# Routing-table setup on the vector engine for a sorted, expert-grouped adapter kernel

A Trainium2 kernel in raw Bass, reviewed for correctness before it was run.

## The reference

~~~python
import numpy as np
import jax
import jax.numpy as jnp
def _softmax(x, axis=-1):
    return jax.nn.softmax(x, axis=axis)
def _gelu(x):
    return jax.nn.gelu(x, approximate=True)
def _silu(x):
    return jax.nn.silu(x)
def _sigmoid(x):
    return jax.nn.sigmoid(x)
def _layernorm(x, axis=-1, eps=1e-05):
    m = jnp.mean(x, axis=axis, keepdims=True)
    v = jnp.var(x, axis=axis, keepdims=True)
    return (x - m) / jnp.sqrt(v + eps)
def _scatter_add(tgt, idx, src, axis=0):
    return tgt.at[idx].add(src)
def _segment_sum(src, seg, n):
    return jax.ops.segment_sum(src, seg, n)
kernel_name = 'mk_cond_seq_d1_seqx_r4_557c2a'
def setup_inputs(seed: int=0):
    np.random.seed(seed)
    _w = jnp.asarray
    def _rec_inputs():
        import jax
        import jax.numpy as jnp
        _rk = jax.random.key(seed)
        x = -1.528e-05 + 0.9999 * jax.random.normal(jax.random.fold_in(_rk, 1), (64, 64, 512), jnp.float32)
        _lenS = 64 - jax.random.randint(jax.random.fold_in(_rk, 7), (64,), 0, max(1, 64 // 4) + 1, jnp.int32)
        _lenS2 = 64 - jax.random.randint(jax.random.fold_in(_rk, 8), (64,), 0, max(1, 64 // 4) + 1, jnp.int32)
        itok_B_1_2 = jax.random.randint(jax.random.fold_in(_rk, 11), (64,), 1, 3, jnp.int32)
        return (x, itok_B_1_2)
    x, itok_B_1_2 = _rec_inputs()
    def _L0_cond_setup():
        import jax, jax.numpy as jnp
        import numpy as np
        B, S, H = (8, 512, 512)
        BN = 256
        E = 3
        LN_EPS = 1e-05
        key = jax.random.key(seed)
        ks = jax.random.split(key, 8)
        stream = jax.random.randint(ks[0], (B,), 0, E, dtype=jnp.int32)
        hidden_states = jax.random.normal(ks[1], (B, S, H), dtype=jnp.float32)
        W_down = jax.random.normal(ks[2], (E, H, BN), dtype=jnp.float32) * 0.02
        b_down = jnp.zeros((E, BN), dtype=jnp.float32)
        W_up = jax.random.normal(ks[3], (E, BN, H), dtype=jnp.float32) * 0.02
        b_up = jnp.zeros((E, H), dtype=jnp.float32)
        ln_w = jnp.ones((E, H), dtype=jnp.float32)
        ln_b = jnp.zeros((E, H), dtype=jnp.float32)
        return {'stream': stream, 'hidden_states': hidden_states, 'W_down': W_down, 'b_down': b_down, 'W_up': W_up, 'b_up': b_up, 'ln_w': ln_w, 'ln_b': ln_b}
    _L0_cond_all = _L0_cond_setup()
    _L0_cond_in = {k: v for k, v in _L0_cond_all.items() if k in ('W_down', 'b_down', 'W_up', 'b_up', 'ln_w', 'ln_b')}
    del _L0_cond_all
    return {'x': x, 'itok_B_1_2': itok_B_1_2, 'L0_cond_W_down': _L0_cond_in['W_down'], 'L0_cond_b_down': _L0_cond_in['b_down'], 'L0_cond_W_up': _L0_cond_in['W_up'], 'L0_cond_b_up': _L0_cond_in['b_up'], 'L0_cond_ln_w': _L0_cond_in['ln_w'], 'L0_cond_ln_b': _L0_cond_in['ln_b']}
def reference(x, itok_B_1_2, L0_cond_W_down, L0_cond_b_down, L0_cond_W_up, L0_cond_b_up, L0_cond_ln_w, L0_cond_ln_b):
    import jax
    import jax.numpy as jnp
    def _L0_cond_ref(stream, hidden_states, W_down, b_down, W_up, b_up, ln_w, ln_b):
        import jax, jax.numpy as jnp
        import numpy as np
        B, S, H = (8, 512, 512)
        BN = 256
        E = 3
        LN_EPS = 1e-05
        Wd = W_down[stream]
        bd = b_down[stream]
        Wu = W_up[stream]
        bu = b_up[stream]
        g = ln_w[stream]
        b = ln_b[stream]
        residual = hidden_states
        h = jnp.einsum('bsh,bhk->bsk', hidden_states, Wd) + bd[:, None, :]
        h = jax.nn.gelu(h, approximate=False)
        h = jnp.einsum('bsk,bkh->bsh', h, Wu) + bu[:, None, :]
        h = residual + h
        mean = jnp.mean(h, axis=-1, keepdims=True)
        var = jnp.mean(jnp.square(h - mean), axis=-1, keepdims=True)
        h = (h - mean) * jax.lax.rsqrt(var + LN_EPS)
        return h * g[:, None, :] + b[:, None, :]
    x = _L0_cond_ref(itok_B_1_2, x, L0_cond_W_down, L0_cond_b_down, L0_cond_W_up, L0_cond_b_up, L0_cond_ln_w, L0_cond_ln_b)
    return x
_drawn_inputs = setup_inputs
def setup_inputs(seed=0):
    import zlib
    import numpy as np
    out = dict(_drawn_inputs(seed))
    spreads = {'L0_cond_b_down': (0.0, 0.413),
     'L0_cond_b_up': (0.0, 0.1),
     'L0_cond_ln_w': (1.0, 0.2),
     'L0_cond_ln_b': (0.0, 0.1)}
    factors = {}
    for name, (base, spread) in spreads.items():
        noise = np.random.default_rng([zlib.crc32(name.encode()), seed]).standard_normal(out[name].shape)
        drawn = base * np.exp(spread * noise) if base else spread * noise
        out[name] = jnp.asarray(drawn.astype(out[name].dtype))
    for name, factor in factors.items():
        out[name] = (out[name] * factor).astype(out[name].dtype)
    return out
~~~

## The kernel before

This version read memory that it had not written, or went out of bounds:

~~~text
RuntimeError: Attempt to read data for sbuf tensor io_table (id: 51) accessed memory that's partially uninitialized
~~~

~~~python
from contextlib import ExitStack
import concourse.bass as bass
from concourse import mybir
F32 = mybir.dt.float32
F32R = mybir.dt.float32r
I32 = mybir.dt.int32
ALU = mybir.AluOpType
ACT = mybir.ActivationFunctionType
P = 128
LN_EPS = 1e-5
def adapter_program(nc, x, itok, w_down, b_down, w_up, b_up, ln_w, ln_b, out):
    B, S, H = x.shape
    E, _, BN = w_down.shape
    assert 2 * S == P and H % P == 0 and BN % P == 0 and B & (B - 1) == 0
    assert E == 3
    KH = H // P
    KB = BN // P
    B_ROWS = E + E * H // BN
    TILES = (B + E - 1) // 2
    SLOTS = 2 * TILES
    RANGE = 1 << (E * B - 1).bit_length()
    assert RANGE * SLOTS < 2 ** 24
    TO_EVEN = 1.5 * 2 ** 24
    LAST = TILES - 2
    FAR = 8
    DEEP = 4
    PAR = 2
    UNROLL = FAR
    STORE_A_LAG = FAR + 8
    STORE_B_LAG = 6
    YBANKS = 4
    EARLY = 3
    WARM_UPS = 9, 3, 2
    with ExitStack() as ctx:
        def sb(name, shape, dt=F32):
            return ctx.enter_context(nc.sbuf_tensor(name, shape, dt))
        def ps(name, shape, dt=F32):
            return ctx.enter_context(nc.psum_tensor(name, shape, dt))
        def sem(name):
            return ctx.enter_context(nc.semaphore(name))
        ident = sb("ident", [P, P])
        half_neg = sb("half_neg", [P, 1])
        top_row = sb("top_row", [1, E], I32)
        ones = sb("ones", [P, P])
        biases = sb("biases", [P, BN])
        biases_hi = sb("biases_hi", [P, BN], F32R)
        biases_lo = sb("biases_lo", [P, BN], F32R)
        pick = sb("pick", [P, B_ROWS, P], F32R)
        gelu_junk = sb("gelu_junk", [P, 1])
        before = sb("before", [B, B])
        slot_row = sb("slot_row", [B, SLOTS])
        batch_col = sb("batch_col", [B, 1])
        wd = sb("wd", [P, E, KH, BN])
        wd_hi = sb("wd_hi", [P, E * KH * BN], F32R)
        wd_lo = sb("wd_lo", [P, E * KH * BN], F32R)
        wu = sb("wu", [P, E, KB, H])
        wu_hi = sb("wu_hi", [P, E * KB * H], F32R)
        wu_lo = sb("wu_lo", [P, E * KB * H], F32R)
        bd_rows = sb("bd_rows", [P, E * BN])
        bu_rows = sb("bu_rows", [P, E * H])
        lnw_rows = sb("lnw_rows", [P, E * H])
        lnb_rows = sb("lnb_rows", [P, E * H])
        itok_all_i = sb("itok_all_i", [B, B], I32)
        itok_all = sb("itok_all", [B, B])
        itok_own = sb("itok_own", [B, 1])
        own_only = sb("own_only", [B, B])
        same_before = sb("same_before", [B, B])
        rank = sb("rank", [B, 1])
        of_expert = sb("of_expert", [B, E - 1, B])
        count = sb("count", [B, E - 1])
        even_count = sb("even_count", [B, E - 1])
        behind = sb("behind", [B, E - 1])
        slots_before = sb("slots_before", [B, E - 1])
        ahead = sb("ahead", [B, 1])
        pos = sb("pos", [B, 1])
        code = sb("code", [B, 1])
        key_col = sb("key_col", [B, 1])
        onehot = sb("onehot", [B, SLOTS])
        zero_row = sb("zero_row", [1, SLOTS])
        key_filled = sb("key_filled", [1, 1 + SLOTS], I32)
        key_f = sb("key_f", [1, 1 + SLOTS])
        slot_batch = sb("slot_batch", [1, SLOTS], I32)
        slot_batch_f = sb("slot_batch_f", [1, SLOTS])
        slot_same = sb("slot_same", [1, SLOTS])
        slot_store = sb("slot_store", [1, SLOTS], I32)
        io_table = sb("io_table", [1, 3 * (TILES + STORE_A_LAG)], I32)
        tile_expert = sb("tile_expert", [1, TILES], I32)
        up_down = sb("up_down", [1, 2 * TILES], I32)
        x_sb = sb("x_sb", [P, FAR, H])
        xb = sb("xb", [P, DEEP, H])
        xT_hi = sb("xT_hi", [P, PAR, KH * P], F32R)
        xT_lo = sb("xT_lo", [P, PAR, KH * P], F32R)
        hb = sb("hb", [P, PAR, BN])
        g = sb("g", [P, PAR, BN])
        gT_hi = sb("gT_hi", [P, PAR, KB * P], F32R)
        gT_lo = sb("gT_lo", [P, PAR, KB * P], F32R)
        r_stats = sb("r_stats", [P, DEEP, 6])
        r_mv = sb("r_mv", [P, DEEP, 2])
        var_eps = sb("var_eps", [P, DEEP])
        rstd = sb("rstd", [P, DEEP])
        scaled = sb("scaled", [P, DEEP, H])
        normed = sb("normed", [P, PAR, H])
        res = sb("res", [P, FAR, H])
        xT_ps = [ps(f"xT_ps{i}", [P, KH * P]) for i in range(PAR)]
        hg_ps = [ps(f"hg_ps{i}", [P, 2 * BN]) for i in range(PAR)]
        h_ps = [hg[:, 0:BN] for hg in hg_ps]
        gT_ps = [hg[:, BN:2 * BN] for hg in hg_ps]
        y_ps = [ps(f"y_ps{i}", [P, H]) for i in range(YBANKS)]
        key_ps = hg_ps[1]
        bd_banks = [y_ps[E][:], hg_ps[0][:, 0:E * BN - H]]
        itok_in = sem("itok_in")
        wd_in = [sem(f"wd_in{e}") for e in range(E)]
        wu_in = [sem(f"wu_in{e}") for e in range(E)]
        biases_in = sem("biases_in")
        lnw_in = sem("lnw_in")
        lnb_in = sem("lnb_in")
        const_raw = sem("const_raw")
        const_ready = sem("const_ready")
        pick_ready = sem("pick_ready")
        ones_ready = sem("ones_ready")
        biases_clear = sem("biases_clear")
        biases_hi_ready = sem("biases_hi_ready")
        biases_lo_ready = sem("biases_lo_ready")
        sorting = sem("sorting")
        key_ready = sem("key_ready")
        slots_ready = sem("slots_ready")
        wd_hi_ready = sem("wd_hi_ready")
        wd_hi_last = sem("wd_hi_last")
        wu_hi_ready = sem("wu_hi_ready")
        wd_lo_ready = sem("wd_lo_ready")
        wu_lo_ready = sem("wu_lo_ready")
        x_in = [sem(f"x_in{i}") for i in range(FAR)]
        xT_ready = sem("xT_ready")
        xhi_ready = sem("xhi_ready")
        xlo_ready = sem("xlo_ready")
        h_ready = sem("h_ready")
        hb_ready = sem("hb_ready")
        g_ready = sem("g_ready")
        gT_ready = sem("gT_ready")
        ghi_ready = sem("ghi_ready")
        glo_ready = sem("glo_ready")
        y_ready = sem("y_ready")
        xb_ready = sem("xb_ready")
        up_spread = sem("up_spread")
        down_spread = sem("down_spread")
        bd_ready = sem("bd_ready")
        bu_ready = sem("bu_ready")
        seeded = sem("seeded")
        stats_ready = sem("stats_ready")
        mv_ready = sem("mv_ready")
        var_ready = sem("var_ready")
        rstd_ready = sem("rstd_ready")
        scaled_ready = sem("scaled_ready")
        normed_ready = sem("normed_ready")
        res_ready = sem("res_ready")
        last_ready = sem("last_ready")
        stored = [sem(f"stored{i}") for i in range(FAR)]
        def ds(start, n):
            return bass.ds(start, n)
        def expert_of(eng, t):
            return nc.values_load(tile_expert[0:1, ds(t, 1)], engines=[eng.engine], min_val=0, max_val=E - 1,
                                  skip_runtime_bounds_check_because="the sort clamps the experts")
        def landed_count(t, c):
            return 32 * (t // FAR + 1) if isinstance(t, int) else t * (32 // FAR) + 32 - (32 // FAR) * (c % FAR)
        def tiles(eng, step, first, last):
            whole = (last + 1 - first) // UNROLL
            with eng.Fori(0, whole) as k:
                for c in range(UNROLL):
                    step(k * UNROLL + (first + c), (first + c) % UNROLL)
            for t in range(first + whole * UNROLL, last + 1):
                step(t, t % UNROLL)
        def from_tile(t, n):
            return not isinstance(t, int) or t >= n
        def exists(t):
            return not isinstance(t, int) or 0 <= t < TILES
        def rows_of(vector, rows):
            flat = vector if len(vector.shape) == 1 else vector.rearrange("e n -> (e n)")
            return flat.rearrange("(a n) -> a n", a=1).broadcast_to([rows, flat.shape[0]])
        def load_w_down(eng, e):
            eng.dma_start(wd[:, e, :, :], w_down[e].rearrange("(c p) n -> p c n", p=P)).then_inc(wd_in[e], 16)
        def load_half(eng, c, half, batch):
            rows = x[ds(batch, 1), :, :].rearrange("a s h -> (a s) h")
            eng.dma_start(x_sb[half * S:(half + 1) * S, c % FAR, :], rows).then_inc(x_in[c % FAR], 16)
        def load_w_up(eng, slot, e):
            eng.dma_start(wu[:, slot, :, :], w_up[ds(e, 1), :, :].rearrange("a (c p) n -> p (a c) n", p=P)).then_inc(
                wu_in[slot], 16)
        def w_down_high(eng, e):
            copy = eng.copy if eng is nc.scalar else eng.tensor_copy
            eng.wait_ge(wd_in[e], 16)
            return copy(wd_hi[:, e * KH * BN:(e + 1) * KH * BN], wd[:, e, :, :].rearrange("p c n -> p (c n)"))
        def w_down_low(eng, e):
            part = slice(e * KH * BN, (e + 1) * KH * BN)
            return eng.tensor_tensor(wd_lo[:, part], wd[:, e, :, :].rearrange("p c n -> p (c n)"),
                                     wd_hi[:, part].bitcast(F32), ALU.subtract)
        def w_up_low(eng, e):
            part = slice(e * KB * H, (e + 1) * KB * H)
            return eng.tensor_tensor(wu_lo[:, part], wu[:, e, :, :].rearrange("p c n -> p (c n)"),
                                     wu_hi[:, part].bitcast(F32), ALU.subtract)
        block = ctx.enter_context(nc.Block())
        @block.sync
        def _(sp):
            sp.wait_ge(biases_clear, 1)
            sp.dma_start(biases[0:E, :], b_down).then_inc(biases_in, 16)
            sp.dma_start(biases[E:B_ROWS, :], b_up.rearrange("e (a n) -> (e a) n", n=BN)).then_inc(biases_in, 16)
            last_regs = [sp.alloc_register(f"last{i}") for i in range(2 * EARLY - 1)]
            io_regs = [sp.alloc_register(f"io{i}") for i in range(3)]
            def entries(t, first, n):
                sp.reg_load(io_regs[:n], io_table[0:1, ds(3 * t + first, n)])
                return [sp.snap(reg, min_val=0, max_val=B - 1) for reg in io_regs[:n]]
            def load(t, c, batches):
                if from_tile(t, FAR):
                    sp.wait_ge(xT_ready, t - FAR + 1)
                    sp.wait_ge(xb_ready, t - FAR + 1)
                for half in range(2):
                    load_half(sp, c, half, batches[half])
            def store(t, c, batch):
                if isinstance(t, int) and t >= LAST:
                    sp.wait_ge(last_ready, t - LAST + 1)
                else:
                    sp.wait_ge(res_ready, t + 1)
                sp.dma_start(out[ds(batch, 1), :, :].rearrange("a s h -> (a s) h"), res[0:S, c % FAR, :],
                             bounds_check="skip_entire_dma").then_inc(stored[c % FAR], 16)
            head_regs = [sp.alloc_register(f"head{i}") for i in range(4)]
            sp.wait_ge(slots_ready, 1)
            sp.reg_load(head_regs, io_table[0:1, 0:4])
            for t in range(2):
                load_half(sp, t, 0, sp.snap(head_regs[3 * t], min_val=0, max_val=B - 1))
            sp.wait_ge(slots_ready, 2)
            sp.reg_load(head_regs, io_table[0:1, 5:9])
            load_w_up(sp, 0, sp.snap(head_regs[0], min_val=0, max_val=E - 1))
            load(2, 2, [sp.snap(reg, min_val=0, max_val=B - 1) for reg in head_regs[1:3]])
            load_w_up(sp, 1, sp.snap(head_regs[3], min_val=0, max_val=E - 2) + 1)
            sp.dma_start(lnw_rows[:], rows_of(ln_w, P)).then_inc(lnw_in, 16)
            sp.reg_load(head_regs[:3], io_table[0:1, 9:12])
            load(3, 3, [sp.snap(reg, min_val=0, max_val=B - 1) for reg in head_regs[:2]])
            load_w_up(sp, 2, sp.snap(head_regs[2], min_val=0, max_val=E - 3) + 2)
            sp.dma_start(lnb_rows[:], rows_of(ln_b, P)).then_inc(lnb_in, 16)
            load(4, 4, entries(4, 0, 2))
            for t in range(5, STORE_A_LAG):
                load(t, t, entries(t, 0, 2))
            sp.wait_ge(slots_ready, 3)
            def body(t, c):
                batch_a, batch_b, out_a = entries(t, 0, 3)
                load(t, c, (batch_a, batch_b))
                store(t - STORE_A_LAG, c - STORE_A_LAG, out_a)
            tiles(sp, body, STORE_A_LAG, TILES - 1)
            sp.reg_load(last_regs, slot_store[0:1, SLOTS - 2 * EARLY:SLOTS - 1])
            for t in range(TILES - STORE_A_LAG, TILES - EARLY):
                store(t, t, *entries(t + STORE_A_LAG, 2, 1))
            for i in range(EARLY):
                t = TILES - EARLY + i
                store(t, t, sp.snap(last_regs[2 * i], min_val=0, max_val=B - 1))
            for i in range(FAR):
                sp.wait_ge(stored[i], 32 * len(range(i, TILES, FAR)))
        @block.gpsimd
        def _(pool):
            pool.memset(ident[:], 0.0).then_inc(const_raw, 1)
            pool.memset(before[:], 0.0).then_inc(const_raw, 1)
            pool.memset(half_neg[:], -0.5).then_inc(const_ready, 1)
            pool.iota(slot_row[:], pattern=[[1, SLOTS]], base=0, channel_multiplier=0,
                      allow_small_or_imprecise_dtypes=True).then_inc(const_ready, 1)
            pool.iota(batch_col[:], pattern=[[0, 1]], base=0, channel_multiplier=1,
                      allow_small_or_imprecise_dtypes=True).then_inc(const_ready, 1)
            pool.iota(top_row[:], pattern=[[-1, E]], base=E - 1, channel_multiplier=0).then_inc(const_ready, 1)
            pool.wait_ge(const_raw, 2)
            pool.affine_select(out=before[:], in_=before[:], compare_op=ALU.is_ge, fill=1.0, base=0,
                               pattern=[[1, B]], channel_multiplier=-1).then_inc(const_ready, 1)
            pool.affine_select(out=ident[:], in_=ident[:], compare_op=ALU.not_equal, fill=1.0, base=0,
                               pattern=[[-1, P]], channel_multiplier=1).then_inc(const_ready, 1)
            pool.wait_ge(const_ready, 6)
            pool.tensor_copy(pick[:], ident[:, 0:B_ROWS].unsqueeze(2).broadcast_to([P, B_ROWS, P])).then_inc(
                pick_ready, 1)
            w_down_high(pool, E - 1).then_inc(wd_hi_last, 1)
            pool.wait_ge(slots_ready, 2)
            def add_bias(t, c):
                e = expert_of(pool, t)
                pool.wait_ge(x_in[c % FAR], landed_count(t, c))
                if from_tile(t, DEEP):
                    pool.wait_ge(seeded, t - DEEP + 1)
                pool.tensor_tensor(xb[:, c % DEEP, :], x_sb[:, c % FAR, :], bu_rows[:, ds(e * H, H)],
                                   ALU.add).then_inc(xb_ready, 1)
            def power(t, c):
                pool.wait_ge(var_ready, t + 1)
                pool.tensor_tensor(rstd[:, c % DEEP:c % DEEP + 1], var_eps[:, c % DEEP:c % DEEP + 1], half_neg[:],
                                   ALU.pow).then_inc(rstd_ready, 1)
            def shift(t, c):
                e = expert_of(pool, t)
                pool.wait_ge(normed_ready, t + 1)
                if from_tile(t, FAR):
                    pool.wait_ge(stored[c % FAR], landed_count(t - FAR, c))
                pool.tensor_tensor(res[:, c % FAR, :], normed[:, c % PAR, :], lnb_rows[:, ds(e * H, H)],
                                   ALU.add).then_inc(res_ready, 1)
            pool.wait_ge(bu_ready, E)
            for t in range(DEEP):
                add_bias(t, t)
            pool.wait_ge(lnb_in, 16)
            def body(t, c):
                if exists(t - 1):
                    shift(t - 1, c - 1)
                power(t, c)
                add_bias(t + DEEP, c + DEEP)
            for t in range(FAR + 1):
                body(t, t)
            tiles(pool, body, FAR + 1, TILES - 1 - DEEP)
            shift(LAST - 3, LAST - 3)
            power(LAST - 2, LAST - 2)
            power(LAST - 1, LAST - 1)
            shift(LAST - 2, LAST - 2)
            power(LAST, LAST)
            shift(LAST - 1, LAST - 1)
            power(LAST + 1, LAST + 1)
        @block.scalar
        def _(act):
            act.dma_start(itok_all_i[:], rows_of(itok, B)).then_inc(itok_in, 16)
            for e in range(E):
                load_w_down(act, e)
            act.wait_ge(const_ready, 1)
            act.activation(gelu_junk[:], half_neg[:], ACT.Gelu)
            def place(t):
                return nc.values_load(slot_store[0:1, ds(2 * t + 1, 1)], engines=[act.engine], min_val=0,
                                      max_val=B - 1,
                                      skip_runtime_bounds_check_because="the DMA skips what is beyond B - 1")
            def store(t, c, batch=None):
                if batch is None:
                    batch = place(t)
                if isinstance(t, int) and t >= LAST:
                    act.wait_ge(last_ready, t - LAST + 1)
                else:
                    act.wait_ge(res_ready, t + 1)
                act.dma_start(out[ds(batch, 1), :, :].rearrange("a s h -> (a s) h"), res[S:P, c % FAR, :],
                              bounds_check="skip_entire_dma").then_inc(stored[c % FAR], 16)
            def x_hi(t, c):
                act.wait_ge(xT_ready, t + 1)
                act.copy(xT_hi[:, c % PAR, :], xT_ps[c % PAR][:]).then_inc(xhi_ready, 1)
            def gelu(t, c):
                act.wait_ge(hb_ready, t + 1)
                act.activation(g[:, c % PAR, :], hb[:, c % PAR, :], ACT.Gelu).then_inc(g_ready, 1)
            def g_hi(t, c):
                act.wait_ge(gT_ready, t + 1)
                act.copy(gT_hi[:, c % PAR, :], gT_ps[c % PAR]).then_inc(ghi_ready, 1)
            def seed(t, c):
                act.wait_ge(xb_ready, t + 1)
                if from_tile(t, YBANKS):
                    act.wait_ge(scaled_ready, t - YBANKS + 1)
                act.copy(y_ps[c % YBANKS][:], xb[:, c % DEEP, :]).then_inc(seeded, 1)
            def rescale(t, c):
                act.wait_ge(scaled_ready, t + 1)
                act.wait_ge(rstd_ready, t + 1)
                if from_tile(t, PAR):
                    act.wait_ge(res_ready, t - PAR + 1)
                act.activation(normed[:, c % PAR, :], scaled[:, c % DEEP, :], ACT.Copy,
                               scale=rstd[:, c % DEEP:c % DEEP + 1]).then_inc(normed_ready, 1)
            def wu_high(e):
                act.wait_ge(wu_in[e], 16)
                act.copy(wu_hi[:, e * KB * H:(e + 1) * KB * H],
                         wu[:, e, :, :].rearrange("p c n -> p (c n)")).then_inc(wu_hi_ready, 1)
            def keep_up_bias(e):
                act.wait_ge(up_spread, e + 1)
                act.copy(bu_rows[:, e * H:(e + 1) * H], y_ps[e][:]).then_inc(bu_ready, 1)
            head_regs = [act.alloc_register(f"act_head{i}") for i in range(4)]
            w_down_high(act, 0).then_inc(wd_hi_ready, 1)
            act.wait_ge(biases_in, 32)
            act.copy(biases_hi[:], biases[:]).then_inc(biases_hi_ready, 1)
            w_down_high(act, 1).then_inc(wd_hi_ready, 1)
            act.wait_ge(slots_ready, 1)
            act.reg_load(head_regs, io_table[0:1, 1:5])
            for t in range(2):
                load_half(act, t, 1, act.snap(head_regs[3 * t], min_val=0, max_val=B - 1))
            for e in range(E):
                keep_up_bias(e)
            x_hi(0, 0)
            x_hi(1, 1)
            wu_high(0)
            gelu(0, 0)
            g_hi(0, 0)
            seed(0, 0)
            x_hi(2, 2)
            wu_high(1)
            def body(t, c):
                seed(t, c)
                if from_tile(t, 2):
                    g_hi(t - 1, c - 1)
                if from_tile(t, STORE_B_LAG):
                    store(t - STORE_B_LAG, c - STORE_B_LAG)
                gelu(t, c)
                x_hi(t + 2, c + 2)
                if from_tile(t, 3):
                    rescale(t - 3, c - 3)
            body(1, 1)
            wu_high(2)
            for t in range(2, STORE_B_LAG):
                body(t, t)
            act.wait_ge(slots_ready, 3)
            for t in range(STORE_B_LAG, STORE_B_LAG + 2):
                body(t, t)
            tiles(act, body, STORE_B_LAG + 2, TILES - 3)
            last_places = [place(t) for t in range(TILES - EARLY, TILES)]
            last = TILES - 1
            g_hi(last - 2, last - 2)
            seed(last - 1, last - 1)
            gelu(last - 1, last - 1)
            rescale(last - 4, last - 4)
            store(last - 7, last - 7)
            g_hi(last - 1, last - 1)
            seed(last, last)
            gelu(last, last)
            rescale(last - 3, last - 3)
            store(last - 6, last - 6)
            g_hi(last, last)
            rescale(last - 2, last - 2)
            store(last - 5, last - 5)
            store(last - 4, last - 4)
            store(last - 3, last - 3)
            for t, batch in zip(range(TILES - EARLY, TILES), last_places):
                store(t, t, batch)
        @block.vector
        def _(dve):
            steps = [0]
            def link(ins):
                steps[0] += 1
                ins.then_inc(sorting, 1)
                dve.wait_ge(sorting, steps[0])
            dve.memset(ones[:], 1.0).then_inc(ones_ready, 1)
            dve.memset(biases[:], 0.0).then_inc(biases_clear, 1)
            dve.memset(key_filled[0:1, 0:1], -1)
            dve.memset(zero_row[:], 0.0)
            dve.wait_ge(const_ready, 6)
            dve.wait_ge(itok_in, 16)
            link(dve.tensor_scalar(itok_all[:], itok_all_i[:], 0.0, float(E - 1), ALU.max, ALU.min))
            dve.scalar_tensor_tensor(out=own_only[:], in0=itok_all[:], scalar=1.0, in1=ident[0:B, 0:B],
                                     op0=ALU.mult, op1=ALU.mult, accum_out=itok_own[:])
            for e in range(E - 1):
                last = dve.tensor_scalar(of_expert[:, e, :], itok_all[:], float(e), None, ALU.is_equal, ALU.add,
                                         accum_out=count[:, e:e + 1])
            link(last)
            for e in range(E - 1):
                dve.tensor_scalar(behind[:, e:e + 1], itok_own[:], float(e + 1), None, ALU.is_ge)
            dve.tensor_scalar(code[:], itok_own[:], float(B), batch_col[:], ALU.mult, ALU.add)
            link(dve.scalar_tensor_tensor(out=same_before[:], in0=itok_all[:], scalar=itok_own[:], in1=before[:],
                                          op0=ALU.is_equal, op1=ALU.mult, accum_out=rank[:]))
            link(dve.tensor_scalar(even_count[:], count[:], 0.5, TO_EVEN, ALU.add, ALU.add))
            link(dve.scalar_tensor_tensor(out=slots_before[:], in0=even_count[:], scalar=-TO_EVEN, in1=behind[:],
                                          op0=ALU.add, op1=ALU.mult, accum_out=ahead[:]))
            link(dve.tensor_tensor(pos[:], rank[:], ahead[:], ALU.add))
            dve.tensor_scalar(key_col[:], pos[:], float(RANGE), code[:], ALU.mult, ALU.add)
            dve.tensor_scalar(onehot[:], slot_row[:], pos[:], None, ALU.is_equal).then_inc(key_ready, 1)
            dve.wait_ge(key_ready, 2)
            link(dve.tensor_tensor_scan(key_filled[:, 1:1 + SLOTS], key_ps[0:1, 0:SLOTS], zero_row[:], 0.0,
                                        ALU.max, ALU.max))
            io_view = io_table[:].rearrange("p (t n) -> p t n", n=3)
            dve.tensor_scalar(io_view[:, 0:TILES, 0:2], key_filled[:, 1:1 + SLOTS].rearrange("p (t n) -> p t n", n=2),
                              B - 1, None, ALU.bitwise_and).then_inc(slots_ready, 1)
            first_expert = tile_expert[:, 0:1].broadcast_to([1, E])
            link(dve.tensor_scalar(tile_expert[:], key_filled[:, 1:1 + SLOTS:2], B.bit_length() - 1, RANGE // B - 1,
                                   ALU.logical_shift_right, ALU.bitwise_and))
            dve.tensor_tensor(io_view[:, 1:1 + E, 2], first_expert, top_row[:], ALU.min)
            pair_view = up_down[:].rearrange("p (t n) -> p t n", n=2)
            dve.tensor_tensor(pair_view[:, :, 0], tile_expert[:], tile_expert[:, 0:1].broadcast_to([1, TILES]),
                              ALU.subtract)
            dve.tensor_copy(pair_view[:, 0:TILES - 1, 1], tile_expert[:, 1:TILES]).then_inc(slots_ready, 1)
            dve.wait_ge(biases_hi_ready, 1)
            dve.tensor_tensor(biases_lo[:], biases[:], biases_hi[:].bitcast(F32), ALU.subtract).then_inc(
                biases_lo_ready, 1)
            near_regs = [dve.alloc_register(f"near{i}") for i in range(4)]
            def experts_near(t):
                dve.reg_load(near_regs, tile_expert[0:1, ds(t - 2, 4)])
                return [dve.snap(reg, min_val=0, max_val=E - 1) for reg in near_regs]
            def keep_down_bias(part):
                dve.wait_ge(down_spread, part + 1)
                n = bd_banks[part].shape[1]
                dve.tensor_copy(bd_rows[:, part * H:part * H + n], bd_banks[part]).then_inc(bd_ready, 1)
            for e in range(E - 1):
                dve.wait_ge(wd_hi_ready, e + 1)
                w_down_low(dve, e).then_inc(wd_lo_ready, 1)
            for part in range(len(bd_banks)):
                keep_down_bias(part)
            dve.wait_ge(wd_hi_last, 1)
            w_down_low(dve, E - 1).then_inc(wd_lo_ready, 1)
            dve.wait_ge(slots_ready, 2)
            def x_lo(t, c):
                dve.wait_ge(xhi_ready, t + 1)
                dve.tensor_tensor(xT_lo[:, c % PAR, :], xT_ps[c % PAR][:], xT_hi[:, c % PAR, :].bitcast(F32),
                                  ALU.subtract).then_inc(xlo_ready, 1)
            def down_bias(t, c, e=None):
                if e is None:
                    e = expert_of(dve, t)
                dve.wait_ge(h_ready, t + 1)
                dve.tensor_tensor(hb[:, c % PAR, :], h_ps[c % PAR], bd_rows[:, ds(e * BN, BN)],
                                  ALU.add).then_inc(hb_ready, 1)
            def g_lo(t, c):
                dve.wait_ge(ghi_ready, t + 1)
                dve.tensor_tensor(gT_lo[:, c % PAR, :], gT_ps[c % PAR], gT_hi[:, c % PAR, :].bitcast(F32),
                                  ALU.subtract).then_inc(glo_ready, 1)
            def stats(t, c):
                dve.wait_ge(y_ready, t + 1)
                dve.bn_stats(r_stats[:, c % DEEP, :], y_ps[c % YBANKS][:]).then_inc(stats_ready, 1)
            def mean_var(t, c):
                dve.bn_aggr(r_mv[:, c % DEEP, :], r_stats[:, c % DEEP, :]).then_inc(mv_ready, 1)
            def variance(t, c):
                dve.wait_ge(mv_ready, t + 1)
                dve.tensor_scalar(var_eps[:, c % DEEP:c % DEEP + 1], r_mv[:, c % DEEP, 1:2], LN_EPS, None,
                                  ALU.add).then_inc(var_ready, 1)
            def scale(t, c, e=None):
                if e is None:
                    e = expert_of(dve, t)
                if isinstance(t, int) and t == 0:
                    dve.wait_ge(lnw_in, 16)
                dve.wait_ge(mv_ready, t + 1)
                if from_tile(t, DEEP):
                    dve.wait_ge(normed_ready, t - DEEP + 1)
                dve.scalar_tensor_tensor(out=scaled[:, c % DEEP, :], in0=y_ps[c % YBANKS][:],
                                         scalar=r_mv[:, c % DEEP, 0:1], in1=lnw_rows[:, ds(e * H, H)],
                                         op0=ALU.subtract, op1=ALU.mult).then_inc(scaled_ready, 1)
            def shift_last(t, e):
                dve.wait_ge(scaled_ready, t + 1)
                dve.wait_ge(rstd_ready, t + 1)
                dve.wait_ge(stored[t % FAR], landed_count(t - FAR, t))
                dve.scalar_tensor_tensor(out=res[:, t % FAR, :], in0=scaled[:, t % DEEP, :],
                                         scalar=rstd[:, t % DEEP:t % DEEP + 1], in1=lnb_rows[:, ds(e * H, H)],
                                         op0=ALU.mult, op1=ALU.add).then_inc(last_ready, 1)
            def wu_low(e):
                dve.wait_ge(wu_hi_ready, e + 1)
                w_up_low(dve, e).then_inc(wu_lo_ready, 1)
            x_lo(0, 0)
            x_lo(1, 1)
            dve.wait_ge(bd_ready, len(bd_banks))
            down_bias(0, 0)
            wu_low(0)
            g_lo(0, 0)
            down_bias(1, 1)
            x_lo(2, 2)
            wu_low(1)
            def body(t, c):
                near = experts_near(t) if from_tile(t, 2) else [None] * 4
                if exists(t - 1):
                    stats(t - 1, c - 1)
                if exists(t):
                    g_lo(t, c)
                if exists(t - 1):
                    dve.wait_ge(stats_ready, t)
                if exists(t + 1):
                    down_bias(t + 1, c + 1, near[3])
                if exists(t - 1):
                    mean_var(t - 1, c - 1)
                if exists(t - 1):
                    variance(t - 1, c - 1)
                if exists(t + 2):
                    x_lo(t + 2, c + 2)
                if exists(t - 1):
                    scale(t - 1, c - 1, near[1])
                return near[3], near[2]
            body(1, 1)
            wu_low(2)
            body(2, 2)
            dve.tensor_copy(key_f[:], key_filled[:])
            link(dve.tensor_scalar(slot_batch[:], key_filled[:, 1:1 + SLOTS], B - 1, None, ALU.bitwise_and))
            link(dve.tensor_copy(slot_batch_f[:], slot_batch[:]))
            link(dve.tensor_tensor(slot_same[:], key_f[:, 1:1 + SLOTS], key_f[:, 0:SLOTS], ALU.is_equal))
            link(dve.scalar_tensor_tensor(out=slot_store[:], in0=slot_same[:], scalar=float(B), in1=slot_batch_f[:],
                                     op0=ALU.mult, op1=ALU.add))
            dve.tensor_copy(io_view[:, STORE_A_LAG:, 2], slot_store[:, 0:SLOTS:2]).then_inc(slots_ready, 1)
            for t in range(3, 6):
                body(t, t % UNROLL)
            tiles(dve, body, 6, TILES - 3)
            e_last = body(TILES - 2, TILES - 2)
            last = TILES - 1
            stats(last - 1, last - 1)
            g_lo(last, last)
            dve.wait_ge(stats_ready, last)
            mean_var(last - 1, last - 1)
            variance(last - 1, last - 1)
            scale(last - 1, last - 1, e_last[1])
            stats(last, last)
            dve.wait_ge(stats_ready, last + 1)
            mean_var(last, last)
            variance(last, last)
            scale(last, last, e_last[0])
            shift_last(last - 1, e_last[1])
            shift_last(last, e_last[0])
        @block.tensor
        def _(pe):
            def warm_up(times, bank):
                for _ in range(times):
                    pe.matmul(bank[:, 0:P], ones[:], ones[:], start=True, stop=True)
            pe.wait_ge(ones_ready, 1)
            warm_up(WARM_UPS[0], xT_ps[1])
            pe.wait_ge(key_ready, 1)
            pe.matmul(key_ps[0:1, 0:SLOTS], key_col[:], onehot[:], start=True, stop=True).then_inc(key_ready, 1)
            def spread_row(bank, n, row):
                for part in (biases_hi, biases_lo):
                    mm = pe.matmul(bank[:, n * BN:(n + 1) * BN], pick[:, row, :], part[:],
                                   start=(n == 0 and part is biases_hi), stop=(part is biases_lo), skip_group_check=True)
                return mm
            warm_up(WARM_UPS[1], xT_ps[1])
            pe.wait_ge(pick_ready, 1)
            pe.wait_ge(biases_lo_ready, 1)
            for e in range(E):
                spread_row(y_ps[e], 0, E + 2 * e)
                spread_row(y_ps[e], 1, E + 2 * e + 1).then_inc(up_spread, 1)
            spread_row(bd_banks[0], 0, 0)
            spread_row(bd_banks[0], 1, 1).then_inc(down_spread, 1)
            spread_row(bd_banks[1], 0, 2).then_inc(down_spread, 1)
            warm_up(WARM_UPS[2], xT_ps[1])
            expert_regs = [pe.alloc_register(f"expert{i}") for i in range(2)]
            def experts_from(t):
                pe.reg_load(expert_regs, up_down[0:1, ds(2 * t, 2)])
                return [pe.snap(reg, min_val=0, max_val=E - 1) for reg in expert_regs]
            def up_slot(t):
                pe.reg_load(expert_regs[:1], up_down[0:1, ds(2 * t, 1)])
                return pe.snap(expert_regs[0], min_val=0, max_val=E - 1)
            def transpose_x(t, c):
                pe.wait_ge(x_in[c % FAR], landed_count(t, c))
                for k in range(KH):
                    mm = pe.transpose(xT_ps[c % PAR][:, k * P:(k + 1) * P], x_sb[:, c % FAR, k * P:(k + 1) * P], ident[:])
                mm.then_inc(xT_ready, 1)
            def down(t, c, e):
                w0 = e * (KH * BN)
                pe.wait_ge(xhi_ready, t + 1)
                h = h_ps[c % PAR]
                for x_half, w_half in ((xT_hi, wd_hi), (xT_hi, wd_lo), (xT_lo, wd_hi)):
                    if isinstance(t, int) and t == 0 and w_half is wd_lo:
                        pe.wait_ge(wd_lo_ready, E)
                    if x_half is xT_lo:
                        pe.wait_ge(xlo_ready, t + 1)
                    for k in range(KH):
                        mm = pe.matmul(h, x_half[:, c % PAR, k * P:(k + 1) * P], w_half[:, ds(w0 + k * BN, BN)],
                                       start=(w_half is wd_hi and x_half is xT_hi and k == 0),
                                       stop=(x_half is xT_lo and k == KH - 1))
                mm.then_inc(h_ready, 1)
            def transpose_g(t, c):
                pe.wait_ge(g_ready, t + 1)
                for k in range(KB):
                    mm = pe.transpose(gT_ps[c % PAR][:, k * P:(k + 1) * P], g[:, c % PAR, k * P:(k + 1) * P], ident[:])
                mm.then_inc(gT_ready, 1)
            def up(t, c, e):
                w0 = e * (KB * H)
                pe.wait_ge(ghi_ready, t + 1)
                if isinstance(t, int) and t == 0:
                    pe.wait_ge(wu_hi_ready, 1)
                if isinstance(t, int) and t == 1:
                    pe.wait_ge(wu_hi_ready, 2)
                if isinstance(t, int) and t == 2:
                    pe.wait_ge(wu_hi_ready, 3)
                pe.wait_ge(seeded, t + 1)
                for n, (g_half, w_half) in enumerate(((gT_hi, wu_hi), (gT_hi, wu_lo), (gT_lo, wu_hi))):
                    if isinstance(t, int) and t == 0 and n == 1:
                        pe.wait_ge(wu_lo_ready, 1)
                    if isinstance(t, int) and t == 1 and n == 1:
                        pe.wait_ge(wu_lo_ready, 2)
                    if isinstance(t, int) and t == 2 and n == 1:
                        pe.wait_ge(wu_lo_ready, 3)
                    if g_half is gT_lo:
                        pe.wait_ge(glo_ready, t + 1)
                    for k in range(KB):
                        mm = pe.matmul(y_ps[c % YBANKS][:], g_half[:, c % PAR, k * P:(k + 1) * P],
                                       w_half[:, ds(w0 + k * H, H)], start=False,
                                       stop=(n == 2 and k == KB - 1), skip_group_check=True)
                mm.then_inc(y_ready, 1)
            pe.wait_ge(slots_ready, 2)
            transpose_x(0, 0)
            transpose_x(1, 1)
            pe.wait_ge(wd_hi_ready, E - 1)
            pe.wait_ge(wd_hi_last, 1)
            pe.wait_ge(bd_ready, len(bd_banks))
            down(0, 0, expert_of(pe, 0))
            e0, e1 = experts_from(0)
            down(1, 1, e1)
            transpose_g(0, 0)
            transpose_x(2, 2)
            up(0, 0, e0)
            transpose_x(3, 3)
            def body(t, c):
                e_up, e_down = experts_from(t)
                transpose_g(t, c)
                down(t + 1, c + 1, e_down)
                if exists(t + 3):
                    transpose_x(t + 3, c + 3)
                up(t, c, e_up)
            body(1, 1)
            body(2, 2)
            tiles(pe, body, 3, TILES - 4)
            body(TILES - 3, TILES - 3)
            body(TILES - 2, TILES - 2)
            e_up = up_slot(TILES - 1)
            transpose_g(TILES - 1, TILES - 1)
            up(TILES - 1, TILES - 1, e_up)
_INS = ['x', 'itok_B_1_2', 'L0_cond_W_down', 'L0_cond_b_down', 'L0_cond_W_up', 'L0_cond_b_up', 'L0_cond_ln_w',
        'L0_cond_ln_b']
def kernel(**inputs):
    import numpy as _np
    import concourse.bacc as _bacc
    from concourse import mybir as _mybir
    from concourse.bass_utils import run_bass_kernel_spmd as _run
    nc = _bacc.Bacc("TRN2", target_bir_lowering=False, num_devices=1)
    arrays, args = {}, []
    for name in _INS:
        a = _np.ascontiguousarray(inputs[name])
        arrays[f"in_{name}_dram"] = a
        args.append(nc.dram_tensor(f"in_{name}_dram", a.shape, _mybir.dt.from_np(a.dtype), kind="ExternalInput").ap())
    shape = inputs['x'].shape
    args.append(nc.dram_tensor("out_dram", shape, _mybir.dt.float32, kind="ExternalOutput").ap())
    adapter_program(nc, *args)
    r = _run(nc, [arrays], core_ids=[0])
    return r.results[0]["out_dram"]
~~~

## The change

The kernel sorts 64 sequences by expert and packs them two to a tile. It then pipelines down-projection, GELU, up-projection, residual and layer norm across all five engines. One interleaved table, `io_table`, gives the DMA queues each tile's two load indices, plus a third column holding early expert numbers and the lagged store indices. The change gives the third entry of the table's first row a defined value, so that the short multi-register loads at the head of the pipeline read only initialised words.

~~~diff
--- before.py
+++ after.py
@@ -422,8 +422,9 @@
                 dve.wait_ge(sorting, steps[0])
             dve.memset(ones[:], 1.0).then_inc(ones_ready, 1)
             dve.memset(biases[:], 0.0).then_inc(biases_clear, 1)
             dve.memset(key_filled[0:1, 0:1], -1)
+            dve.memset(io_table[0:1, 2:3], 0)
             dve.memset(zero_row[:], 0.0)
             dve.wait_ge(const_ready, 6)
             dve.wait_ge(itok_in, 16)
             link(dve.tensor_scalar(itok_all[:], itok_all_i[:], 0.0, float(E - 1), ALU.max, ALU.min))
~~~

## The check

The check is the build for the chip, then a run in the instruction-level simulator with its race detector on. The run must end, and the outputs must be finite and agree with the reference within bounds. The ways it can end:

A. it passes
B. a data race: two accesses to the same memory (SBUF, PSUM or DRAM) that nothing orders, a PSUM bank conflict among them
C. a semaphore race: a wait that different increments can meet, or an increment or clear that is not ordered with a wait and can change what the wait sees
D. deadlock or hang: instructions wait on each other for ever, whether the build finds the cycle, the simulator stops, or the run times out
E. NaN or inf turns up in an output or on the way
F. wrong values: finite, but they differ from the reference by more than the check allows
G. a read of memory that was never written or still holds another tile's data, or an access out of bounds
H. the build refuses the kernel: no space, an operand or instruction that the hardware rules do not allow, or a check of the builder such as low-precision accumulation
I. the chip stops the program with an error

## The review, before the run

Sizes: B=64, E=3, TILES=33, SLOTS=66, STORE_A_LAG=16. `io_table` has 3*49=147 words.

**Initialisation of `io_table` (highest risk).**
Writers:
- The batch `tensor_scalar` fills 3t and 3t+1 for t=0..32.
- `io_view[:, 1:1 + E, 2]` fills 5, 8 and 11.
- `io_view[:, STORE_A_LAG:, 2]` fills 3t+2 for t=16..48.
- The new memset fills word 2.

Readers:
- SP `io_table[0:1, 0:4]` and ACT `io_table[0:1, 1:5]` both include word 2, the only hole, now filled. It lands in `head_regs[2]` on SP and `head_regs[1]` on ACT, and neither is snapped, so its value does not matter.
- SP `5:9` and `9:12` are covered.
- `entries(t, 0, 2)` for t=4..15 reads only batch words.
- `entries(t, 0, 3)` runs for t=16..32, where column 2 is filled.
- `entries(t + STORE_A_LAG, 2, 1)` reaches word 137.

No unwritten word is read.

**Order of the memset.** It carries no increment. Several `link(...)` waits and the `slots_ready` increment follow it on the same in-order engine, and both readers wait for `slots_ready` 1. `key_col`, covered by the increment on `onehot`, relies on the same pattern.

**Table writes beside early reads.** After `slots_ready` 1 the words read are 0..4 while DVE writes 5, 8 and 11. Before `slots_ready` 3, SP reads at most word 46 while DVE writes from word 50. These are disjoint even as bounding ranges.

**Other tables.** `up_down[65]` is never written. `experts_from(31)` stops at 63 and `up_slot(32)` reads 64. `experts_near(31)` reads `tile_expert[29:33]`. `last_regs` reads `slot_store[60:65]`. All are safe.

**Sort.** The key is pos*256 + e*64 + batch, below 2^24. Adding 0.5 and then 1.5*2^24 rounds an odd count up to even, and position 0 is always occupied. Repeated keys give a store index of at least 64, which `skip_entire_dma` drops. With experts 1 and 2, up slots are 0 and 1. `min(e0, 2-i)+i` loads the right weights.

**Loop coverage.** PE: 1, 2, 3..29, 30, 31, then 32. ACT body: 1..30, then 31 and 32 by hand. DVE body: 1..31, plus the tail. Pool shifts 0..30, and `shift_last` does 31 and 32. SP stores 0..16, 17..29, 30..32. The final `stored` waits match (five tiles in slot 0, four elsewhere).

**Reuse in flight.**
- `x_sb`: the load waits for `xT_ready` and `xb_ready` at t-7.
- `xT_ps`: `transpose_x(t+3)` follows `down(t+1)`, which waited for both halves.
- `hg_ps`: `down(t+2)` follows `up(t)`, which waited for `ghi_ready` and `glo_ready`.
- `y_ps`: `seed` waits for `scaled_ready` at t-3.
- `var_eps`: `variance(t)` follows `add_bias(t)` through `xb_ready`, `seeded` and `y_ready`, and Pool issues that after `power(t-4)`.
- `res`: `shift` waits for both stores of t-8. The symbolic `landed_count` gives 32 for t-8=0 and for t-8=7.

**Deadlock.** Pool `shift(8)` needs SP `store(0)`, in SP body 16 after `load(16)`. That load needs tile 8 transposed (PE body 5) and biased (Pool body 4), both earlier. DVE's third `slots_ready` needs only ACT work up to body 3, while ACT waits for it after body 5.

**PSUM bits and banks.** The spread matmuls write all 512 columns of each `y_ps` bank, so every bit is set before the ACT seed and the `start=False` accumulation. On the PSUM page of the Trainium skill, engine writes leave those bits alone. `key_ps` and the down-bias banks are drained before reuse, through `slots_ready` 2 and `bd_ready` 2.

**Numerics and build.** Three-term split fp32r products, GELU, and pow(-0.5) after adding epsilon follow the reference. The one-word int32 memset has the same form as the existing one on `key_filled`.

The least trusted place is the head and tail use of `io_table`, including stored indices above the `max_val=B - 1` declared in `entries`. The DMA bounds check covers that.

Chances: A 87%, B 4%, C 1%, D 2%, E 0.5%, F 2%, G 2.5%, H 0.5%, I 0.5%.
Forecast: A.

## The result

The version passed the check. It also gave the right result on a Trainium2 chip.

## Why

**The hole in the table.** `io_table` holds 3 * (33 + 16) = 147 words. The batch write `io_view[:, 0:TILES, 0:2]` fills words 3t and 3t+1 for t = 0..32. The write to `io_view[:, 1:1 + E, 2]` fills words 5, 8 and 11. The write to `io_view[:, STORE_A_LAG:, 2]` fills words 3t+2 from word 50 on.

The sync engine reads `io_table[0:1, 0:4]` and the scalar engine reads `io_table[0:1, 1:5]`, so both cross word 2. Nothing wrote that word before the change. The earlier run stopped on a partially uninitialised `io_table`. With `dve.memset(io_table[0:1, 2:3], 0)` as the only difference, the run passes. That pair of runs decides the cause. The message does not say which of the two loads raised it.

The value 0 should not matter. From these loads both engines snap only `head_regs[3 * t]` for t = 0 and 1, which are words 0 and 3 on sync and words 1 and 4 on scalar. No run with another value is shown.

**Order of the new write.** The memset has no increment of its own. It precedes, on the same vector queue, several `link(...)` waits and the batch write that carries `.then_inc(slots_ready, 1)`. Both readers first execute `wait_ge(slots_ready, 1)`. Placing the memset after that increment would have let a head load run ahead of it (not run).

**Writes beside reads.** After the first `slots_ready`, words 0..4 are read while words 5, 8 and 11 are written. Before the third, sync reads up to word 46 (tile 15) while the vector engine writes from word 50. Widening the first load to reach word 5 would have met an unordered write (not run).

**A sister hole, avoided by a narrow read.** `up_down[65]` is never written. `up_slot` loads only `ds(2 * t, 1)`, which is word 64 for tile 32. Calling `experts_from` there would have read word 65, the same kind of fault (not run).

**Buffers of two.** `x_hi(t+2)` overwrites the half of `xT_hi` that `down(t)` read. It waits for `xT_ready` t+3, and `transpose_x(t+2)` follows `down(t)` in the tensor engine's order. `down(t+2)` reuses a bank of `hg_ps` only after `up(t)`, which waited for `ghi_ready` and `glo_ready`. Moving `transpose_x` ahead of `down` in the body would remove the first guard (not run).

**Seeded accumulation.** `spread_row` writes all 512 columns of every `y_ps` bank, so the written-bits are set before `seed` copies data in and `up` adds with `start=False`. Leaving one bank out of that setup would have rested the sum on bits this kernel had not set (not run).

**Padding slots.** 64 sequences fill 66 slots, so two slots always repeat the key before them. `slot_same * B + slot_batch` gives those slots an index of at least 64, and `bounds_check="skip_entire_dma"` drops the store. Both runs of this version therefore exercise that path.

**Not settled.** The inputs draw only experts 1 and 2, so no sequence routed to expert 0 was tested. The margin of the value check is not shown.

## On a chip

A simulator pass alone may leave open, for instance, whether a vector instruction that reads what the one just before it wrote gets fresh data; the Trainium skill's VectorE page reports stale reads there on trn2 without a semaphore. This code puts `stats_ready`, `mv_ready` and `link(...)` between such pairs, and the stated chip run gave the right result. One result is reported, so rarer timings are not covered by anything shown.

## The review in hindsight

The forecast was right. The step that decided it was listing the words each write to `io_table` fills against the words each register load reads, and concluding that word 2 was "the only hole, now filled". The review then closed the order of the memset through `slots_ready` and saw that the value loaded from word 2 is never snapped.

There is one real gap. The list under "Reuse in flight" leaves out several buffers, among them the two-deep SBUF buffers `xT_hi`, `xT_lo`, `hb`, `g`, `gT_hi` and `gT_lo`. These six hold, and the issue order on the tensor engine, together with the semaphore waits, shows it. `transpose_x(t+2)` follows `down(t)`, `transpose_g(t+2)` follows `up(t)`, and `down(t+2)` follows `transpose_g(t+1)`. The review did not show this.

The place it trusted least was the head and tail use of `io_table`, including store indices above `B - 1`. Two such slots occur for any draw, but they are odd slots or slot 64, which `place` and `last_regs` read, so `entries` never reads one.

## What to carry to other kernels

When a multi-word load reads an interleaved table, list every word it covers, including those whose registers are never used, and find a writer for each. A word that nobody uses still counts as an uninitialised read. When a fix adds an initialising compute write without its own increment, find the later increment, on a compute instruction or a drain of the same engine, that every reader waits for; an increment on a nop or on a DMA issued from that engine does not by itself show that the write completed, without a wait or an explicit drain of that engine in between. Then look for other holes in sibling tables, because the message shown names one tensor, where the run stopped.
